# A change to a kernel

A Trainium2 kernel in Tile for eight cores. Each change is traced through the code before it is run; then its result is given, and at the end why.

## The inputs

From the reference program:

~~~python
kernel_name = 'mk_recurrent_d1_jaxref_r4_f56dfe'
_drawn_inputs = setup_float32
def setup_float32(seed: int=0):
    np.random.seed(seed)
    _w = jnp.asarray
    def _L0_attn_setup():
        import jax, jax.numpy as jnp
        import numpy as np
        HEADS = 16
        key = jax.random.key(0)
        ks = jax.random.split(key, 5)
        B, T, D = (2, 512, 512)
        s = 0.02
        return {'x': jax.random.normal(ks[0], (B, T, D), dtype=jnp.float32), 'Wq': jax.random.normal(ks[1], (D, D), dtype=jnp.float32) * s, 'Wk': jax.random.normal(ks[2], (D, D), dtype=jnp.float32) * s, 'Wv': jax.random.normal(ks[3], (D, D), dtype=jnp.float32) * s, 'Wo': jax.random.normal(ks[4], (D, D), dtype=jnp.float32) * s}
    _L0_attn_in = _L0_attn_setup()
    def _L0_ffn_setup():
        import jax, jax.numpy as jnp
        import numpy as np
        LN_EPS = 1e-05
        Q_EPS = 1e-05
        def ternary_quantize(w):
            scale = jnp.mean(jnp.abs(w))
            return jnp.clip(jnp.round(w / (scale + Q_EPS)), -1.0, 1.0)
        def layernorm(x, gamma, beta):
            mu = jnp.mean(x, axis=-1, keepdims=True)
            var = jnp.mean(jnp.square(x - mu), axis=-1, keepdims=True)
            return (x - mu) * jax.lax.rsqrt(var + LN_EPS) * gamma + beta
        key = jax.random.key(0)
        k_x, k_w = jax.random.split(key)
        B, S, D_IN, D_OUT = (4, 512, 512, 512)
        x = jax.random.normal(k_x, (B, S, D_IN), dtype=jnp.float32)
        std = np.sqrt(2.0 / D_OUT).astype(np.float32)
        weight = jax.random.normal(k_w, (D_OUT, D_IN), dtype=jnp.float32) * std
        bias = jnp.zeros((D_OUT,), dtype=jnp.float32)
        ln_gamma = jnp.ones((D_IN,), dtype=jnp.float32)
        ln_beta = jnp.zeros((D_IN,), dtype=jnp.float32)
        return {'x': x, 'weight': weight, 'bias': bias, 'ln_gamma': ln_gamma, 'ln_beta': ln_beta}
    _L0_ffn_in = _L0_ffn_setup()
    _d = {'L0_attn_x': _L0_attn_in['x'], 'L0_attn_Wq': _L0_attn_in['Wq'], 'L0_attn_Wk': _L0_attn_in['Wk'], 'L0_attn_Wv': _L0_attn_in['Wv'], 'L0_attn_Wo': _L0_attn_in['Wo'], 'L0_ffn_weight': _L0_ffn_in['weight'], 'L0_ffn_bias': _L0_ffn_in['bias'], 'L0_ffn_ln_gamma': _L0_ffn_in['ln_gamma'], 'L0_ffn_ln_beta': _L0_ffn_in['ln_beta']}
    _x0 = _d['L0_attn_x']
    _d['L0_attn_x'] = jax.random.normal(jax.random.fold_in(jax.random.key(0), 1), (2, 2048, 512), dtype=_x0.dtype)
    del _x0
    return _d
def setup_float32(seed=0):
    import zlib
    import numpy as np
    out = dict(_drawn_inputs(seed))
    spreads = {'L0_ffn_bias': (0.0, 0.8), 'L0_ffn_ln_gamma': (1.0, 0.6), 'L0_ffn_ln_beta': (0.0, 0.8)}
    factors = {'L0_attn_Wq': 8.0, 'L0_attn_Wk': 8.0}
    for name, (base, spread) in spreads.items():
        noise = np.random.default_rng([zlib.crc32(name.encode()), seed]).standard_normal(out[name].shape)
        drawn = base * np.exp(spread * noise) if base else spread * noise
        out[name] = jnp.asarray(drawn.astype(out[name].dtype))
    for name, factor in factors.items():
        out[name] = (out[name] * factor).astype(out[name].dtype)
    return out
def setup_inputs():
    return {k: jnp.asarray(v).astype(jnp.bfloat16) for k, v in setup_float32(0).items()}
~~~

## The kernel

This version passes the check below.

~~~python
from concourse import bass, mybir
ACT = mybir.ActivationFunctionType
OP = mybir.AluOpType
BF = mybir.dt.bfloat16
F32 = mybir.dt.float32
ENG = mybir.EngineType
N_CORES = 8
GROUPS = [list(range(N_CORES))]
T = 2048
D = 512
P = 128
NT = T // P
DH = 32
CW = 48
VW = 4 * CW
SCALE = 1.0 / (T ** 0.5)
EPS = 1e-5
CHUNKS = [(0, 256), (256, 512), (768, 512), (1280, 512), (1792, 256)]
OWN_TILES = [[0, 4], [1], [2], [3]]
ACT_EVAC = (0, 1)
BG = 0.42
DIRECT = (3, 4)
def input_shard_spec():
    eight = ("core_a", "core_b", "hbm")
    return {
        "L0_attn_x": ("core_a", None, None),
        "L0_attn_Wq": (None, eight),
        "L0_attn_Wk": (None, eight),
        "L0_attn_Wv": (None, eight),
    }
def kernel(tc, ins, outs):
    nc = tc.nc
    x, out = ins["L0_attn_x"], outs[0]
    pid = nc.sync.partition_id()
    grp = nc.sync.snap(pid % 4)
    with (
        tc.sbuf_pool(name="const", bufs=1) as cst,
        tc.sbuf_pool(name="data", bufs=1) as dat,
        tc.sbuf_pool(name="work", bufs=2) as wrk,
        tc.sbuf_pool(name="probs", bufs=10) as prb,
        tc.sbuf_pool(name="gpl", bufs=3) as gpl,
        tc.sbuf_pool(name="hold", bufs=3) as hld,
        tc.psum_pool(name="ps_s", bufs=2) as ps_s,
        tc.psum_pool(name="ps_a", bufs=1) as ps_a,
        tc.psum_pool(name="ps_m", bufs=2) as ps_m,
    ):
        def bank(shape, dt, name):
            return ps_m.tile(shape, dt, name=name, tag="bank")
        def evac(on_act, dst, src):
            if on_act:
                nc.scalar.copy(dst, src)
            else:
                nc.vector.tensor_copy(dst, src)
        def own_of(i):
            k = next(k for k, m in enumerate(OWN_TILES) if i in m)
            r0 = sum(CHUNKS[m][1] // 4 for m in OWN_TILES[k] if m < i)
            return k, r0, CHUNKS[i][1] // 4
        xown = [dat.tile([P, D], BF, name=f"xown{k}") for k in range(4)]
        ends = x[:, :, :].rearrange("o (q r) d -> (o q) r d", r=256)[0:8:7, bass.ds(grp * 64, 64), :]
        nc.sync.dma_start(out=xown[0][:], in_=ends)
        for i in (1, 2, 3):
            t0, w = CHUNKS[i]
            src = x[0:1, t0:t0 + w, :][:, bass.ds(grp * P, P), :].rearrange("o p d -> (o p) d")
            nc.sync.dma_start(out=xown[i][:], in_=src)
        wsb = {}
        for name in ("Wk", "Wq", "Wv"):
            w = cst.tile([P, 4, 64], BF, name=f"w_{name}")
            nc.scalar.dma_start(out=w[:], in_=ins[f"L0_attn_{name}"][:, :].rearrange("(k p) c -> p k c", p=P))
            wsb[name] = w
        fw = cst.tile([P, 4, D], BF, name="fw")
        nc.sync.dma_start(out=fw[:], in_=ins["L0_ffn_weight"][:, :].rearrange("(k p) c -> p k c", p=P))
        wo = cst.tile([P, 4, D], BF, name="wo")
        gb = cst.tile([8, P], BF, name="gb")
        brow = cst.tile([1, D], BF, name="brow")
        def late_loads():
            nc.sync.dma_start(out=gb[0:4, :], in_=ins["L0_ffn_ln_gamma"][:].rearrange("(k p) -> k p", p=P))
            nc.sync.dma_start(out=gb[4:8, :], in_=ins["L0_ffn_ln_beta"][:].rearrange("(k p) -> k p", p=P))
            nc.sync.dma_start(out=brow[:], in_=ins["L0_ffn_bias"][:].rearrange("(o d) -> o d", o=1))
            nc.sync.dma_start(out=wo[:], in_=ins["L0_attn_Wo"][:, :].rearrange("(k p) c -> p k c", p=P))
        half = cst.tile([P, 4], F32, name="half")
        nc.gpsimd.memset(half[:], -0.5)
        idn = cst.tile([P, P], BF, name="idn")
        nc.gpsimd.memset(idn[:], 1.0)
        nc.gpsimd.affine_select(out=idn[:], in_=idn[:], pattern=[[-1, P]], base=0, channel_multiplier=1,
                                compare_op=OP.is_equal, fill=0.0)
        ones = cst.tile([1, P], BF, name="ones")
        nc.vector.memset(ones[:], 1.0)
        warm = cst.tile([1, 1], F32, name="warm")
        nc.scalar.activation(warm[:], half[0:1, 0:1], ACT.Exp)
        V = cst.tile([P, NT, VW], BF, name="V")
        fil = cst.tile([P, D], BF, name="fil")
        nc.vector.memset(fil[:], 0.0)
        hm = cst.tile([P, 2], F32, name="hm")
        nc.gpsimd.memset(hm[:], 0.0)
        for h in range(2):
            for b in range(2):
                nc.gpsimd.memset(hm[64 * b + 32 * h:64 * b + 32 * h + 32, h:h + 1], 1.0)
        ones_f = cst.tile([P, P], F32, name="ones_f")
        hot = cst.tile([P, 80], BF, name="hot")
        ind = cst.tile([64, NT], BF, name="ind")
        def late_constants():
            nc.vector.memset(V[:].rearrange("p j (c e) -> p (j c) e", e=CW)[:, :, DH:CW], 1.0)
            nc.gpsimd.memset(ones_f[:], 1.0)
            nc.gpsimd.memset(hot[:], 0.0)
            nc.gpsimd.memset(hot[:, 15:48:32], 1.0)
            nc.gpsimd.memset(ind[:], 1.0)
            for m in (0, 32):
                d = ind[m:m + 32, :]
                nc.gpsimd.affine_select(out=d, in_=d, pattern=[[-1, NT]], base=-1, channel_multiplier=1,
                                        compare_op=OP.is_ge, fill=0.0)
        def spin(n):
            ps = bank([P, D], F32, "spin")
            for _ in range(n):
                nc.tensor.matmul(ps[:], lhsT=fil[:, 0:P], rhs=fil[:], start=True, stop=True)
        stt = [cst.tile([P, 6], F32, name=f"st{k}") for k in range(4)]
        mv = [cst.tile([P, 2], F32, name=f"mv{k}") for k in range(4)]
        rs = [cst.tile([P, 1], F32, name=f"rs{k}") for k in range(4)]
        xn = [dat.tile([P, D], BF, name=f"xn{k}") for k in range(4)]
        xoT = [dat.tile([P, 4, P], BF, name=f"xoT{k}") for k in range(4)]
        def stats(k):
            nc.vector.bn_stats(stt[k][:], xown[k][:])
            nc.vector.bn_aggr(mv[k][:], stt[k][:])
            nc.vector.tensor_scalar_add(rs[k][:], mv[k][:, 1:2], EPS)
            nc.gpsimd.tensor_tensor(rs[k][:], rs[k][:], half[:, 0:1], op=OP.pow)
        def norm(k):
            nc.vector.tensor_scalar(xn[k][:], xown[k][:], mv[k][:, 0:1], rs[k][:, 0:1], OP.subtract, OP.mult)
        def tr_own(k):
            tp = bank([P, 4, P], BF, "tp")
            for d in range(4):
                nc.tensor.transpose(tp[:, d, :], xn[k][:, d * P:(d + 1) * P], idn[:])
            yield 0.3
            evac(True, xoT[k][:], tp[:])
        xg = [dat.tile([P, N_CORES, 4, w // 4], BF, name=f"xg{i}") for i, (t0, w) in enumerate(CHUNKS)]
        def share(i):
            k, r0, n = own_of(i)
            with tc.collective(replica_groups=GROUPS, shared_outs=[xg[i][:]], sems=1) as cc:
                (s,) = cc.sems
                inc = cc.remote_dma_broadcast_einops(xg[i][:], xoT[k][:, :, r0:r0 + n], remote_sem=s,
                                                     repeat="R p k f -> S p R k f")
                cc.wait_inc(s, inc, acquire=[xg[i][:]])
        qT, kT = {}, {}
        def proj_kq(i, name):
            t0, w = CHUNKS[i]
            ps = bank([P, 4, w // 4], F32, "proj")
            for k in range(4):
                for b in range(2):
                    nc.tensor.matmul(ps[64 * b:64 * b + 64, :, :], lhsT=wsb[name][:, k, :],
                                     rhs=xg[i][:, 4 * b:4 * b + 4, k, :], start=k == 0, stop=k == 3,
                                     tile_position=(0, 64 * b), skip_group_check=True)
                yield w * 0.00055
            src = ps[:].rearrange("p g f -> p (g f)")
            if name == "Wk":
                kT[i] = dat.tile([P, w], BF, name=f"k{i}")
                evac(i in ACT_EVAC, kT[i][:], src)
            else:
                qT[i] = [dat.tile([P, w], BF, name=f"q{i}{h}") for h in range(2)]
                for h in range(2):
                    nc.vector.tensor_scalar(qT[i][h][:], src, hm[:, h:h + 1], None, OP.mult)
        def proj_v(i, part=0):
            t0, w = CHUNKS[i]
            n = w // 4
            per = P // n
            ps = bank([P, 2, 2, 64], F32, "vps")
            for a in range(2):
                for b in range(2):
                    for k in range(4):
                        for u in range(per):
                            g = (2 * part + a) * per + u
                            nc.tensor.matmul(ps[u * n:(u + 1) * n, a, b, :], lhsT=xg[i][:, 4 * b + g, k, :],
                                             rhs=wsb["Wv"][:, k, :], start=k == 0, stop=k == 3,
                                             tile_position=(0, u * n), skip_group_check=True)
                    yield 0.16
            j = t0 // P + 2 * part
            dst = V[:, j:j + 2, :].rearrange("p j (c e) -> p (j c) e", e=CW)[:, :, 0:DH]
            nc.vector.tensor_scalar_mul(dst, ps[:].rearrange("p a b (h e) -> p (a b h) e", e=DH), 0.5)
        def key_tile(j):
            for i, (t0, w) in enumerate(CHUNKS):
                if t0 <= j * P < t0 + w:
                    return i, (j * P - t0) // P
        mine = [dat.tile([P, 2, w], BF, name=f"mine{i}") for i, (t0, w) in enumerate(CHUNKS)]
        acc, probs, held, onorm = {}, {}, {}, {}
        def make_bins(i):
            t0, w = CHUNKS[i]
            segs = [(j, max(0, j * P - t0), w - max(0, j * P - t0)) for j in range((t0 + w) // P)]
            first = segs[:1]
            diag = [s for s in segs[1:] if s[0] * P >= t0]
            full = [s for s in segs[1:] if s[0] * P < t0]
            bins = []
            for s in first + diag + full:
                for b in bins:
                    if sum(q[2] for q in b) + s[2] <= 512:
                        b.append(s)
                        break
                else:
                    bins.append([s])
            return bins
        BINS = [make_bins(i) for i in range(len(CHUNKS))]
        def scores(i, q, h):
            t0, w = CHUNKS[i]
            b = BINS[i][q]
            sc = ps_s.tile([P, 2, 512], F32, name="sc")
            at = 0
            for (j, off, n) in b:
                kp, ka = key_tile(j)
                for c in range(2):
                    r = slice(64 * c, 64 * c + 64)
                    nc.tensor.matmul(sc[:, c, at:at + n], lhsT=kT[kp][r, ka * P:(ka + 1) * P],
                                     rhs=qT[i][h][r, off:off + n], start=True, stop=True, tile_position=(64 * c, 0))
                at += n
            pt = prb.tile([P, 2, 512], BF, name="pt")
            nc.scalar.activation(pt[:, :, 0:at], sc[:, :, 0:at], ACT.Exp, scale=SCALE)
            at = 0
            for (j, off, n) in b:
                if j * P >= t0:
                    d = pt[:, :, at:at + P]
                    nc.gpsimd.affine_select(out=d, in_=d, pattern=[[0, 2], [1, P]], base=0,
                                            channel_multiplier=-1, compare_op=OP.is_ge, fill=1.0)
                at += n
            probs[i, q, h] = pt
        def masked(dst, i, a, start):
            j = CHUNKS[i][0] // P + a
            nc.tensor.matmul(dst, lhsT=ind[:, j:j + 1].broadcast_to([64, P]), rhs=vtot[:], start=start, stop=True,
                             skip_group_check=True)
        def values(i, q, h):
            t0, w = CHUNKS[i]
            b = BINS[i][q]
            nb = w // 256
            first = q == 0 and h == 0
            last = q == len(BINS[i]) - 1 and h == 1
            if first:
                acc[i] = ps_a.tile([P, 2, 512], F32, name="acc")
            pt = probs.pop((i, q, h))
            if last and i in DIRECT:
                for a in range(w // P):
                    masked(acc[i][:, a // 2, (a % 2) * VW:(a % 2 + 1) * VW], i, a, False)
            fresh = set(range(nb)) if first else set()
            at = 0
            for z, (j, off, n) in enumerate(b):
                for bt in range(2):
                    c = 2 * bt + h
                    for a in range(off // P, w // P):
                        c0 = (a % 2) * VW + c * CW
                        s0 = at + a * P - off
                        nc.tensor.matmul(acc[i][:, a // 2, c0:c0 + CW], lhsT=pt[:, bt, s0:s0 + P],
                                         rhs=V[:, j, c * CW:(c + 1) * CW], start=a // 2 in fresh,
                                         stop=last and z == len(b) - 1, skip_group_check=True)
                        fresh.discard(a // 2)
                at += n
            if last:
                if i in DIRECT:
                    normalise(i, acc.pop(i)[:, 0:nb, 0:2 * VW])
                else:
                    hd = hld.tile([P, 2, 2 * VW], F32, name="held")
                    nc.vector.tensor_copy(hd[:, 0:nb, :], acc.pop(i)[:, 0:nb, 0:2 * VW])
                    held[i] = hd
        def add_masked(i):
            nb = CHUNKS[i][1] // 256
            h = held.pop(i)
            for z in range(nb):
                ps = bank([P, 2 * VW], F32, "mps")
                for a in range(2):
                    masked(ps[:, a * VW:(a + 1) * VW], i, 2 * z + a, True)
                yield 0.2
                nc.vector.tensor_tensor(h[:, z, :], h[:, z, :], ps[:], OP.add)
            normalise(i, h[:, 0:nb, :])
        def normalise(i, src):
            t0, w = CHUNKS[i]
            nb = w // 256
            s = src.rearrange("p z (c e) -> p z c e", e=CW)
            rec = wrk.tile([P, 2, 8], F32, name="rec")
            nc.vector.reciprocal(rec[:, 0:nb, :].unsqueeze(3), s[:, :, :, DH:DH + 1])
            o = wrk.tile([P, 4, 2, 2, 64], BF, name="o")
            for z in range(nb):
                ot = o[:, 2 * z:2 * z + 2, :, :, :].rearrange("p a b u e -> p (a b) u e")
                nc.vector.tensor_tensor(ot[:, :, 0, :].rearrange("p c (h e) -> p c h e", e=DH),
                                        s[:, z, :, 0:DH].rearrange("p (c h) e -> p c h e", h=2),
                                        rec[:, z, :].rearrange("p (c h) -> p c h", h=2).unsqueeze(3)
                                        .broadcast_to([P, 4, 2, DH]), OP.mult)
            oo = o[:, 0:w // P, :, :, :].rearrange("p a b u e -> p (a b) u e")
            nc.vector.tensor_copy(oo[:, :, 1, :], oo[:, :, 0, :])
            onorm[i] = o
        recvs = {}
        def swap(i):
            t0, w = CHUNKS[i]
            n = w // 4
            o = onorm.pop(i)
            tp = bank([P, 2, w], BF, "tp")
            for a in range(w // P):
                for b in range(2):
                    nc.tensor.transpose(tp[:, b, a * P:(a + 1) * P], o[:, a, b, :, :].rearrange("p u e -> p (u e)"), idn[:])
                yield 0.16
            nc.vector.tensor_copy(mine[i][:], tp[:])
            recv = dat.tile([P, N_CORES, n], BF, name=f"recv{i}")
            with tc.collective(replica_groups=GROUPS, shared_outs=[recv[:]], sems=1) as cc:
                (s,) = cc.sems
                send = mine[i][:].rearrange("p b (g f) -> p (b g) f", f=n)
                inc = cc.remote_dma_broadcast_einops(recv[:], send, remote_sem=s, rearrange="R p S f -> S p R f")
                cc.wait_inc(s, inc, acquire=[recv[:]])
            recvs[i] = recv
        vtot = cst.tile([64, VW], BF, name="vtot")
        def tile_sums():
            ps = bank([64, VW], F32, "vs")
            for j in range(NT):
                nc.tensor.matmul(ps[:], lhsT=hot[:, 15 - j:79 - j], rhs=V[:, j, :], start=j == 0, stop=j == NT - 1)
                if j % 4 == 3:
                    yield 0.4
            nc.vector.tensor_copy(vtot[:], ps[:])
            nc.vector.tensor_tensor(vtot[32:64, :], ps[32:64, :], vtot[32:64, :], OP.subtract)
        wqT = cst.tile([P, 4, D], BF, name="wqT")
        wgT = cst.tile([P, 4, D], BF, name="wgT")
        gbT = cst.tile([P, 8], F32, name="gbT")
        betaB = cst.tile([P, 4, P], BF, name="betaB")
        bias2 = cst.tile([P, D], F32, name="bias2")
        wqn = cst.tile([P, 4, D], BF, name="wqn")
        tot = cst.tile([P, 1], F32, name="tot")
        cc2 = cst.tile([P, 4], F32, name="cc2")
        fwf = fw[:].rearrange("p k c -> p (k c)")
        def weight_sum():
            junk = cst.tile([P, 4 * D], BF, name="junk")
            nc.scalar.activation(junk[:], fwf, ACT.Abs, accum_out=tot[:])
        def quantize():
            ps = bank([P, 1], F32, "totp")
            nc.tensor.matmul(ps[:], lhsT=ones_f[:], rhs=tot[:], start=True, stop=True)
            tg = bank([P, 8], BF, "tg")
            nc.tensor.transpose(tg[:], gb[:], idn[0:8, 0:8])
            yield 0.2
            thr = cst.tile([P, 2], F32, name="thr")
            c = 0.5 / (D * D)
            nc.vector.tensor_scalar(thr[:, 0:1], ps[:], c, 0.5 * EPS, OP.mult, OP.add)
            nc.vector.tensor_scalar(thr[:, 1:2], ps[:], -c, -0.5 * EPS, OP.mult, OP.add)
            lo = cst.tile([P, 4 * D], BF, name="lo")
            nc.vector.tensor_scalar(lo[:], fwf, thr[:, 1:2], None, OP.is_lt)
            wqf = wqn[:].rearrange("p k c -> p (k c)")
            nc.vector.tensor_scalar(wqf, fwf, thr[:, 0:1], None, OP.is_gt)
            nc.vector.tensor_tensor(wqf, wqf, lo[:], OP.subtract)
            nc.vector.tensor_copy(gbT[:], tg[:])
            nc.vector.tensor_copy(betaB[:], gbT[:, 4:8].unsqueeze(2).broadcast_to([P, 4, P]))
            den = cst.tile([P, 4], F32, name="den2")
            for k in range(4):
                nc.vector.tensor_scalar(den[:, k:k + 1], mv[k][:, 1:2], 1.0 + EPS, EPS * EPS, OP.mult, OP.add)
            nc.vector.reciprocal(den[:], den[:])
            for k in range(4):
                nc.vector.scalar_tensor_tensor(cc2[:, k:k + 1], mv[k][:, 1:2], EPS, den[:, k:k + 1],
                                               op0=OP.add, op1=OP.mult)
            root = cst.tile([P, 4], F32, name="root")
            nc.gpsimd.memset(root[:], 0.5)
            nc.gpsimd.tensor_tensor(cc2[:], cc2[:], root[:], op=OP.pow)
        def quant_tr(k0):
            tp = bank([P, 2, D], BF, "tp")
            for k in range(2):
                for a in range(4):
                    nc.tensor.transpose(tp[:, k, a * P:(a + 1) * P], wqn[:, a, (k0 + k) * P:(k0 + k + 1) * P], idn[:])
                yield 0.3
            nc.vector.tensor_copy(wqT[:, k0:k0 + 2, :], tp[:])
            for k in range(k0, k0 + 2):
                nc.vector.tensor_scalar(wgT[:, k, :], wqT[:, k, :], gbT[:, k:k + 1], None, OP.mult)
        def gate_bias():
            ps = bank([P, D], F32, "bps")
            nc.tensor.matmul(ps[:], lhsT=ones[:], rhs=brow[:], start=True, stop=False)
            for k in range(4):
                nc.tensor.matmul(ps[:], lhsT=betaB[:, k, :], rhs=wqT[:, k, :], start=False, stop=k == 3)
                yield 0.27
            nc.vector.tensor_copy(bias2[:], ps[:])
        gate = [cst.tile([P, D], F32, name=f"gate{k}") for k in range(4)]
        def make_gate(a):
            ps = bank([P, D], F32, "hps")
            for k in range(4):
                nc.tensor.matmul(ps[:], lhsT=xoT[a][:, k, :], rhs=wgT[:, k, :], start=k == 0, stop=k == 3)
                yield 0.27
            h = wrk.tile([P, D], F32, name="h")
            nc.vector.scalar_tensor_tensor(h[:], ps[:], cc2[:, a:a + 1], bias2[:], op0=OP.mult, op1=OP.add)
            th = wrk.tile([P, D], F32, name="th")
            nc.scalar.activation(th[:], h[:], ACT.Tanh, scale=0.5)
            nc.vector.scalar_tensor_tensor(gate[a][:], th[:], 1.0, h[:], op0=OP.add, op1=OP.mult)
        def deliver(i):
            t0, w = CHUNKS[i]
            own, r0, n = own_of(i)
            rows = slice(r0, r0 + n)
            recv = recvs.pop(i)
            ps = [bank([P, D], F32, "ops") for u in range(2)]
            for k in range(4):
                for u in range(2):
                    r = slice(64 * u, 64 * u + 64)
                    nc.tensor.matmul(ps[u][rows, :], lhsT=recv[r, 2 * k + u, :], rhs=wo[r, k, :], start=k == 0,
                                     stop=k == 3, tile_position=(64 * u, r0), skip_group_check=True)
                yield 0.27
            sg = wrk.tile([P, D], F32, name="sg")
            nc.vector.tensor_copy(sg[rows, :], ps[0][rows, :])
            nc.vector.tensor_tensor(sg[rows, :], ps[1][rows, :], sg[rows, :], OP.add)
            nc.vector.tensor_tensor(sg[rows, :], sg[rows, :], gate[own][rows, :], OP.mult)
            fin = wrk.tile([P, D], BF, name="fin")
            nc.vector.tensor_tensor(fin[rows, :], sg[rows, :], xown[own][rows, :], OP.add)
            got = gpl.tile([P, N_CORES, D], BF, name="got")
            with tc.collective(replica_groups=GROUPS, shared_outs=[got[rows, :, :]], sems=1) as cc:
                (s,) = cc.sems
                inc = cc.remote_dma_broadcast_einops(got[rows, :, :], fin[rows, :], remote_sem=s,
                                                     repeat="R p f -> S p R f")
                cc.wait_inc(s, inc, acquire=[got[rows, :, :]])
            for b in range(2):
                dst = out[b, t0:t0 + w, :].rearrange("(g i) d -> i g d", g=4)
                nc.sync.dma_start(out=dst, in_=got[rows, 4 * b:4 * b + 4, :])
        order = [(i, q) for i in range(len(CHUNKS)) for q in range(len(BINS[i]))]
        u0 = [2 * order.index((i, 0)) for i in range(len(CHUNKS))]
        tasks, done, state = [], set(), {"now": 0, "budget": 0.0, "cur": None}
        def task(name, at, f, *a):
            tasks.append((name, at, f, a))
        def call(f):
            f()
            return iter(())
        def step():
            if state["cur"] is None:
                for t in tasks:
                    if t[1] <= state["now"]:
                        tasks.remove(t)
                        state["cur"] = (t[0], t[2](*t[3]))
                        break
                else:
                    return False
            name, gen = state["cur"]
            try:
                state["budget"] -= next(gen)
            except StopIteration:
                done.add(name)
                state["cur"] = None
            return True
        def background():
            state["budget"] = min(state["budget"] + BG, BG)
            while state["budget"] > 0 and step():
                pass
        def finished(*names):
            for n in names:
                while n not in done:
                    if state["cur"] is None:
                        t = next(t for t in tasks if t[0] == n)
                        tasks.remove(t)
                        state["cur"] = (t[0], t[2](*t[3]))
                    step()
        def run(*gens):
            for g in gens:
                for _ in g:
                    pass
        task("v1", 2, proj_v, 1, 0)
        task("v1b", 2, proj_v, 1, 1)
        task("g1", 2, make_gate, 1)
        task("k2", 2, proj_kq, 2, "Wk")
        task("q2", 2, proj_kq, 2, "Wq")
        task("v2", 2, proj_v, 2, 0)
        task("v2b", 2, proj_v, 2, 1)
        task("g2", u0[2], make_gate, 2)
        task("g3", u0[2], make_gate, 3)
        task("k3", u0[2] + 2, proj_kq, 3, "Wk")
        task("q3", u0[2] + 2, proj_kq, 3, "Wq")
        task("v3", u0[2] + 2, proj_v, 3, 0)
        task("v3b", u0[2] + 2, proj_v, 3, 1)
        task("v4", u0[2] + 2, proj_v, 4)
        task("sums", u0[2] + 15, tile_sums)
        task("m0", u0[3], add_masked, 0)
        task("m1", u0[3], add_masked, 1)
        task("m2", u0[3] + 2, add_masked, 2)
        task("s0", u0[3] + 2, swap, 0)
        task("s1", u0[3] + 3, swap, 1)
        task("s2", u0[3] + 4, swap, 2)
        task("k4", u0[3] + 4, proj_kq, 4, "Wk")
        task("q4", u0[3] + 4, proj_kq, 4, "Wq")
        task("d0", u0[3] + 12, deliver, 0)
        task("d1", u0[3] + 14, deliver, 1)
        task("d2", u0[3] + 19, deliver, 2)
        task("s3", u0[4] + 3, swap, 3)
        task("d3", u0[4] + 8, deliver, 3)
        with tc.manual_schedule(engines={ENG.PE, ENG.DVE, ENG.Activation}):
            spin(10)
            stats(0)
            stats(1)
            norm(0)
            run(tr_own(0))
            share(0)
            norm(1)
            run(tr_own(1))
            share(1)
            stats(2)
            stats(3)
            weight_sum()
            spin(3)
            late_constants()
            run(proj_kq(0, "Wk"), proj_kq(0, "Wq"))
            late_loads()
            norm(2)
            norm(3)
            for z, (i, q) in enumerate(order):
                for h in range(2):
                    state["now"] = 2 * z + h
                    if q == 0 and h == 0 and i > 1:
                        finished(f"k{i}", f"q{i}")
                    scores(i, q, h)
                    background()
                    if z == 0 and h == 1:
                        run(proj_v(0), tr_own(2))
                        share(2)
                        run(tr_own(3))
                        share(3)
                        share(4)
                        run(quantize(), quant_tr(0), quant_tr(2))
                        run(proj_kq(1, "Wk"), proj_kq(1, "Wq"), gate_bias(), make_gate(0))
                    if z:
                        pi, pq = order[z - 1]
                        if pi and any(j * P >= CHUNKS[pi][0] for j, _, _ in BINS[pi][pq]):
                            finished(*(n for n in (f"v{pi}", f"v{pi}b") if (n, pi) != ("v4b", 4)))
                        if pi in DIRECT and pq == len(BINS[pi]) - 1:
                            finished("sums")
                        values(pi, pq, h)
            for h in range(2):
                values(*order[-1], h)
            finished(*(t[0] for t in list(tasks)))
            run(swap(4), deliver(4))
~~~

## The check

Each version is built for the chip and then run in the instruction-level simulator with its race detector on. The run must end, and the outputs must be finite and agree with the reference within bounds. A version can fail by a data race, a semaphore race, a deadlock, NaN or inf, wrong values, a read of memory that it has not written, or a refusal by the build. The simulator fills memory that was never written with NaN and refuses most reads of bytes that still belong to an earlier tile. Tile gives a tile its slot at its first write; tiles of one tag take their slots in the order in which the code first writes them, while other ready work may be reordered; a deadlock over slots is found when the kernel is built. The race detector takes semaphore waits and drains, with what follows from them, as order. Queue order serves between TensorE's matmuls and transposes, except in the row-tile case below; on another engine it does not order a compute instruction's write after an earlier compute instruction's read, whatever the distance. It also counts as data races, when nothing orders them, two engines on one PSUM bank and 32-partition quadrant, reads included; two matmuls from different row tiles of one tiling mode into one bank and quadrant; and two Pool instructions in which different Q7 cores both read or both write the same 16 partitions, the cores being counted from each operand's start partition. A wait on an engine's compute instruction covers its earlier compute instructions. Most reads of SBUF or PSUM bytes last written under another tensor's name are refused, padding included.

## Change 1, to the kernel above

~~~diff
--- before.py
+++ after.py
@@ -37,8 +37,7 @@
         tc.sbuf_pool(name="const", bufs=1) as cst,
         tc.sbuf_pool(name="data", bufs=1) as dat,
         tc.sbuf_pool(name="work", bufs=2) as wrk,
-        tc.sbuf_pool(name="probs", bufs=10) as prb,
-        tc.sbuf_pool(name="gpl", bufs=3) as gpl,
+        tc.sbuf_pool(name="probs", bufs=12) as prb,
         tc.sbuf_pool(name="hold", bufs=3) as hld,
         tc.psum_pool(name="ps_s", bufs=2) as ps_s,
         tc.psum_pool(name="ps_a", bufs=1) as ps_a,
@@ -130,14 +129,15 @@
                 nc.tensor.transpose(tp[:, d, :], xn[k][:, d * P:(d + 1) * P], idn[:])
             yield 0.3
             evac(True, xoT[k][:], tp[:])
+        def send(dst, src, **pattern):
+            cc, sems = link
+            sem = sems.pop(0)
+            inc = cc.remote_dma_broadcast_einops(dst, src, remote_sem=sem, **pattern)
+            cc.wait_inc(sem, inc, acquire=[dst])
         xg = [dat.tile([P, N_CORES, 4, w // 4], BF, name=f"xg{i}") for i, (t0, w) in enumerate(CHUNKS)]
         def share(i):
             k, r0, n = own_of(i)
-            with tc.collective(replica_groups=GROUPS, shared_outs=[xg[i][:]], sems=1) as cc:
-                (s,) = cc.sems
-                inc = cc.remote_dma_broadcast_einops(xg[i][:], xoT[k][:, :, r0:r0 + n], remote_sem=s,
-                                                     repeat="R p k f -> S p R k f")
-                cc.wait_inc(s, inc, acquire=[xg[i][:]])
+            send(xg[i][:], xoT[k][:, :, r0:r0 + n], repeat="R p k f -> S p R k f")
         qT, kT = {}, {}
         def proj_kq(i, name):
             t0, w = CHUNKS[i]
@@ -155,7 +155,10 @@
             else:
                 qT[i] = [dat.tile([P, w], BF, name=f"q{i}{h}") for h in range(2)]
                 for h in range(2):
-                    nc.vector.tensor_scalar(qT[i][h][:], src, hm[:, h:h + 1], None, OP.mult)
+                    if h == 0 and i in ACT_EVAC:
+                        nc.scalar.activation(qT[i][h][:], src, ACT.Copy, scale=hm[:, h:h + 1])
+                    else:
+                        nc.vector.tensor_scalar(qT[i][h][:], src, hm[:, h:h + 1], None, OP.mult)
         def proj_v(i, part=0):
             t0, w = CHUNKS[i]
             n = w // 4
@@ -279,7 +282,8 @@
             oo = o[:, 0:w // P, :, :, :].rearrange("p a b u e -> p (a b) u e")
             nc.vector.tensor_copy(oo[:, :, 1, :], oo[:, :, 0, :])
             onorm[i] = o
-        recvs = {}
+        recvs = [dat.tile([P, N_CORES, w // 4], BF, name=f"recv{i}") for i, (t0, w) in enumerate(CHUNKS)]
+        gots = [dat.tile([P, N_CORES, D], BF, name=f"got{k}") for k in range(4)]
         def swap(i):
             t0, w = CHUNKS[i]
             n = w // 4
@@ -290,13 +294,7 @@
                     nc.tensor.transpose(tp[:, b, a * P:(a + 1) * P], o[:, a, b, :, :].rearrange("p u e -> p (u e)"), idn[:])
                 yield 0.16
             nc.vector.tensor_copy(mine[i][:], tp[:])
-            recv = dat.tile([P, N_CORES, n], BF, name=f"recv{i}")
-            with tc.collective(replica_groups=GROUPS, shared_outs=[recv[:]], sems=1) as cc:
-                (s,) = cc.sems
-                send = mine[i][:].rearrange("p b (g f) -> p (b g) f", f=n)
-                inc = cc.remote_dma_broadcast_einops(recv[:], send, remote_sem=s, rearrange="R p S f -> S p R f")
-                cc.wait_inc(s, inc, acquire=[recv[:]])
-            recvs[i] = recv
+            send(recvs[i][:], mine[i][:].rearrange("p b (g f) -> p (b g) f", f=n), rearrange="R p S f -> S p R f")
         vtot = cst.tile([64, VW], BF, name="vtot")
         def tile_sums():
             ps = bank([64, VW], F32, "vs")
@@ -316,14 +314,10 @@
         cc2 = cst.tile([P, 4], F32, name="cc2")
         fwf = fw[:].rearrange("p k c -> p (k c)")
         def weight_sum():
-            junk = cst.tile([P, 4 * D], BF, name="junk")
-            nc.scalar.activation(junk[:], fwf, ACT.Abs, accum_out=tot[:])
+            nc.scalar.activation(wqn[:].rearrange("p k c -> p (k c)"), fwf, ACT.Abs, accum_out=tot[:])
         def quantize():
             ps = bank([P, 1], F32, "totp")
             nc.tensor.matmul(ps[:], lhsT=ones_f[:], rhs=tot[:], start=True, stop=True)
-            tg = bank([P, 8], BF, "tg")
-            nc.tensor.transpose(tg[:], gb[:], idn[0:8, 0:8])
-            yield 0.2
             thr = cst.tile([P, 2], F32, name="thr")
             c = 0.5 / (D * D)
             nc.vector.tensor_scalar(thr[:, 0:1], ps[:], c, 0.5 * EPS, OP.mult, OP.add)
@@ -333,6 +327,10 @@
             wqf = wqn[:].rearrange("p k c -> p (k c)")
             nc.vector.tensor_scalar(wqf, fwf, thr[:, 0:1], None, OP.is_gt)
             nc.vector.tensor_tensor(wqf, wqf, lo[:], OP.subtract)
+        def gate_terms():
+            tg = bank([P, 8], BF, "tg")
+            nc.tensor.transpose(tg[:], gb[:], idn[0:8, 0:8])
+            yield 0.1
             nc.vector.tensor_copy(gbT[:], tg[:])
             nc.vector.tensor_copy(betaB[:], gbT[:, 4:8].unsqueeze(2).broadcast_to([P, 4, P]))
             den = cst.tile([P, 4], F32, name="den2")
@@ -352,8 +350,6 @@
                     nc.tensor.transpose(tp[:, k, a * P:(a + 1) * P], wqn[:, a, (k0 + k) * P:(k0 + k + 1) * P], idn[:])
                 yield 0.3
             nc.vector.tensor_copy(wqT[:, k0:k0 + 2, :], tp[:])
-            for k in range(k0, k0 + 2):
-                nc.vector.tensor_scalar(wgT[:, k, :], wqT[:, k, :], gbT[:, k:k + 1], None, OP.mult)
         def gate_bias():
             ps = bank([P, D], F32, "bps")
             nc.tensor.matmul(ps[:], lhsT=ones[:], rhs=brow[:], start=True, stop=False)
@@ -361,6 +357,8 @@
                 nc.tensor.matmul(ps[:], lhsT=betaB[:, k, :], rhs=wqT[:, k, :], start=False, stop=k == 3)
                 yield 0.27
             nc.vector.tensor_copy(bias2[:], ps[:])
+            for k in range(4):
+                nc.vector.tensor_scalar(wgT[:, k, :], wqT[:, k, :], gbT[:, k:k + 1], None, OP.mult)
         gate = [cst.tile([P, D], F32, name=f"gate{k}") for k in range(4)]
         def make_gate(a):
             ps = bank([P, D], F32, "hps")
@@ -376,7 +374,7 @@
             t0, w = CHUNKS[i]
             own, r0, n = own_of(i)
             rows = slice(r0, r0 + n)
-            recv = recvs.pop(i)
+            recv, got = recvs[i], gots[own]
             ps = [bank([P, D], F32, "ops") for u in range(2)]
             for k in range(4):
                 for u in range(2):
@@ -390,12 +388,7 @@
             nc.vector.tensor_tensor(sg[rows, :], sg[rows, :], gate[own][rows, :], OP.mult)
             fin = wrk.tile([P, D], BF, name="fin")
             nc.vector.tensor_tensor(fin[rows, :], sg[rows, :], xown[own][rows, :], OP.add)
-            got = gpl.tile([P, N_CORES, D], BF, name="got")
-            with tc.collective(replica_groups=GROUPS, shared_outs=[got[rows, :, :]], sems=1) as cc:
-                (s,) = cc.sems
-                inc = cc.remote_dma_broadcast_einops(got[rows, :, :], fin[rows, :], remote_sem=s,
-                                                     repeat="R p f -> S p R f")
-                cc.wait_inc(s, inc, acquire=[got[rows, :, :]])
+            send(got[rows, :, :], fin[rows, :], repeat="R p f -> S p R f")
             for b in range(2):
                 dst = out[b, t0:t0 + w, :].rearrange("(g i) d -> i g d", g=4)
                 nc.sync.dma_start(out=dst, in_=got[rows, 4 * b:4 * b + 4, :])
@@ -439,35 +432,57 @@
             for g in gens:
                 for _ in g:
                     pass
-        task("v1", 2, proj_v, 1, 0)
-        task("v1b", 2, proj_v, 1, 1)
-        task("g1", 2, make_gate, 1)
         task("k2", 2, proj_kq, 2, "Wk")
         task("q2", 2, proj_kq, 2, "Wq")
+        task("gt", 2, gate_terms)
         task("v2", 2, proj_v, 2, 0)
         task("v2b", 2, proj_v, 2, 1)
+        task("gb", u0[2], gate_bias)
+        task("g0", u0[2], make_gate, 0)
+        task("g1", u0[2] + 2, make_gate, 1)
+        task("k3", u0[2] + 4, proj_kq, 3, "Wk")
+        task("q3", u0[2] + 4, proj_kq, 3, "Wq")
         task("g2", u0[2], make_gate, 2)
         task("g3", u0[2], make_gate, 3)
-        task("k3", u0[2] + 2, proj_kq, 3, "Wk")
-        task("q3", u0[2] + 2, proj_kq, 3, "Wq")
         task("v3", u0[2] + 2, proj_v, 3, 0)
         task("v3b", u0[2] + 2, proj_v, 3, 1)
-        task("v4", u0[2] + 2, proj_v, 4)
-        task("sums", u0[2] + 15, tile_sums)
-        task("m0", u0[3], add_masked, 0)
-        task("m1", u0[3], add_masked, 1)
-        task("m2", u0[3] + 2, add_masked, 2)
-        task("s0", u0[3] + 2, swap, 0)
-        task("s1", u0[3] + 3, swap, 1)
-        task("s2", u0[3] + 4, swap, 2)
-        task("k4", u0[3] + 4, proj_kq, 4, "Wk")
-        task("q4", u0[3] + 4, proj_kq, 4, "Wq")
-        task("d0", u0[3] + 12, deliver, 0)
-        task("d1", u0[3] + 14, deliver, 1)
-        task("d2", u0[3] + 19, deliver, 2)
-        task("s3", u0[4] + 3, swap, 3)
-        task("d3", u0[4] + 8, deliver, 3)
-        with tc.manual_schedule(engines={ENG.PE, ENG.DVE, ENG.Activation}):
+        task("v4", u0[3], proj_v, 4)
+        task("sums", u0[3] + 1, tile_sums)
+        task("k4", u0[3] + 2, proj_kq, 4, "Wk")
+        task("m0", u0[3] + 5, add_masked, 0)
+        task("m1", u0[3] + 6, add_masked, 1)
+        task("s0", u0[3] + 8, swap, 0)
+        task("m2", u0[3] + 8, add_masked, 2)
+        task("s1", u0[3] + 9, swap, 1)
+        task("s2", u0[3] + 11, swap, 2)
+        task("q4", u0[3] + 12, proj_kq, 4, "Wq")
+        task("d0", u0[3] + 14, deliver, 0)
+        task("d1", u0[3] + 16, deliver, 1)
+        task("d2", u0[3] + 20, deliver, 2)
+        task("s3", u0[4] + 6, swap, 3)
+        task("d3", u0[4] + 10, deliver, 3)
+        queue = []
+        def drain(keep):
+            for _ in range(2):
+                if len(queue) <= keep:
+                    return
+                i, q, h = queue[0]
+                if (q, h) == (0, 0):
+                    if i and len(queue) < keep + 3 and state["now"] < 2 * len(order):
+                        return
+                if i and q == 0 and h == 0:
+                    finished(*(n for n in (f"v{i}", f"v{i}b") if any(t[0] == n for t in tasks) or
+                               state["cur"] and state["cur"][0] == n))
+                if i in DIRECT and q == len(BINS[i]) - 1:
+                    finished("sums")
+                values(*queue.pop(0))
+        link = [None, None]
+        shared = [t[:] for t in (*xg, *recvs, *gots)]
+        with (
+            tc.manual_schedule(engines={ENG.PE, ENG.DVE, ENG.Activation, ENG.Pool}),
+            tc.collective(replica_groups=GROUPS, shared_outs=shared, sems=15) as cc,
+        ):
+            link[:] = cc, list(cc.sems)
             spin(10)
             stats(0)
             stats(1)
@@ -479,36 +494,33 @@
             share(1)
             stats(2)
             stats(3)
+            norm(2)
+            run(tr_own(2))
+            share(2)
+            norm(3)
+            run(tr_own(3))
+            share(3)
+            share(4)
             weight_sum()
-            spin(3)
+            spin(2)
             late_constants()
+            quantize()
             run(proj_kq(0, "Wk"), proj_kq(0, "Wq"))
             late_loads()
-            norm(2)
-            norm(3)
             for z, (i, q) in enumerate(order):
                 for h in range(2):
                     state["now"] = 2 * z + h
                     if q == 0 and h == 0 and i > 1:
                         finished(f"k{i}", f"q{i}")
                     scores(i, q, h)
+                    queue.append((i, q, h))
                     background()
                     if z == 0 and h == 1:
-                        run(proj_v(0), tr_own(2))
-                        share(2)
-                        run(tr_own(3))
-                        share(3)
-                        share(4)
-                        run(quantize(), quant_tr(0), quant_tr(2))
-                        run(proj_kq(1, "Wk"), proj_kq(1, "Wq"), gate_bias(), make_gate(0))
-                    if z:
-                        pi, pq = order[z - 1]
-                        if pi and any(j * P >= CHUNKS[pi][0] for j, _, _ in BINS[pi][pq]):
-                            finished(*(n for n in (f"v{pi}", f"v{pi}b") if (n, pi) != ("v4b", 4)))
-                        if pi in DIRECT and pq == len(BINS[pi]) - 1:
-                            finished("sums")
-                        values(pi, pq, h)
-            for h in range(2):
-                values(*order[-1], h)
+                        run(proj_v(0), quant_tr(0), quant_tr(2), proj_kq(1, "Wk"), proj_kq(1, "Wq"),
+                            proj_v(1, 0), proj_v(1, 1))
+                    drain(4)
+            state["now"] += 1
             finished(*(t[0] for t in list(tasks)))
+            while queue:
+                drain(0)
             run(swap(4), deliver(4))
~~~

### Trace

1. Hunks in order.
   - `prb` goes from 10 to 12 slots, and pool `gpl` is removed.
   - `send` takes a semaphore from `link`. `share` uses it into `xg`.
   - In `proj_kq`, head 0 of chunks 0 and 1 is written by ScalarE from the "bank" PSUM tile.
   - `recvs` and `gots` become fixed tiles. `swap` and `deliver` use them.
   - `weight_sum` writes its junk into `wqn`. `quantize` loses its transpose part, which becomes `gate_terms`. `wgT` moves into `gate_bias`.
   - The task table is rewritten, and `queue`/`drain` delays `values`.
   - One collective with 15 semaphores wraps everything, and Pool joins the manual schedule.
   - Shares 2 and 3, `quantize` and `proj_v(1, ...)` run earlier.

2. Semaphores. The calls of `send` are 5 in `share`, 5 in `swap` (0 to 3 and 4) and 5 in `deliver`, so 15 for `sems=15`. Each `sems.pop(0)` gives a fresh one, so no wait can be met by another exchange's increment.

3. Do the removed collective blocks leave a landing buffer written twice? The five `xg` and five `recvs` are each received once. `got0` is shared by chunks 0 and 4: `own_of(0)` gives rows 0:64 and `own_of(4)` gives rows 64:128. The output DMA of deliver 0 reads 0:64 only, so a peer's late write to 64:128 does not touch it. The other `gots` serve one chunk each. All are in `shared`, and each read follows `cc.wait_inc(sem, inc, acquire=[dst])`.

4. Source reuse: `fin` has two slots, so deliver 2 rewrites deliver 0's source. The order must come from the tracked read by the remote DMA. The internals of that call are not printed, so this stays as residual risk. `xoT` and `mine` are written once.

5. ScalarE copy: `nc.scalar.activation(qT[i][h][:], src, ACT.Copy, scale=hm[:, h:h + 1])` reads PSUM and takes an fp32 `[P,1]` scale. The Trainium skill's page on ScalarE activation tables allows per-partition scale pointers and PSUM operands. `hm` is filled on Pool earlier. The VectorE read of the same bank for head 1 would be a bank conflict if unordered. Both go through one tensor `ps`, and Tile serialises two engines on one bank within a tensor, so ScalarE and VectorE take turns.

6. Bins. Chunk 0 has 1. Chunk 1 has j0, j2, j3+j5, j4, j1, which is 5. Chunk 2 has 9, chunk 3 has 13. Chunk 4 has j0+j14, j15+j1 and six pairs, which is 8. The total is 36, so there are 72 units and `u0` = 0, 2, 12, 30, 56.

7. `drain(4)` by hand. At now=4 the length is 5 and (0,0,0) goes; at 5 (0,0,1) goes and `held[0]` exists. At 6 and 7 the head is (1,0,0) with length 5 and 6, so it returns. At 8 the length is 7 and two go; at 9 the length is 6 and two go. From then on unit n is consumed at n+4. Chunk 1 ends at 15, chunk 2 at 33, chunk 3 at 59. At most 7 `pt` tiles are alive against 12 slots. After the loop four remain, and `drain(0)` removes them; no head is (i,0,0), so no endless return.

8. Are task inputs present? `m0` starts no earlier than 35 and `m2` no earlier than 38, while `held[2]` exists from 33. `step` takes the first eligible name in list order, so `sums` (31) precedes `m0`, and `v3`, `v3b`, `v4` precede `sums`. `s3` starts at 62 or later and `onorm[3]` exists at 59. `gt` precedes `gb`, which writes `wgT` and `bias2` before `g0`. `gb` (the tile) and `brow` are loaded by `late_loads` before the loop.

9. Does a backlog break the two `o` slots? An order that is enough: swap 0 before `normalise(2)`, swap 1 before `normalise(3)`, swap 2 before `normalise(4)`. The list has m0, m1, s0, m2, so the first holds. Costs against 0.42 per unit from now=12: gb, g0, g1 3.24; k3, q3 2.25; g2, g3 2.16; v3, v3b 1.28; v4 0.64; sums 1.6; k4 0.56; m0, m1, s0, m2, s1 1.96. That is 13.7, about 33 units, so s1 ends near 45, ahead of 59. s2 follows near 47. Three `held` tiles fit three slots.

10. Could a half-run generator be lost at the end, since `finished(*(t[0] for t in list(tasks)))` names only unstarted tasks? d2 ends near 55 and s3 by 63. d3 starts at 66: budget 0.42, two yields of 0.27; at 67 two more; at 68 the budget is 0.18 and the generator ends. Nothing is pending at 71.

11. V reads: `drain` calls `finished` for v{i} and v{i}b at (i,0,0). v0, v1 and v1b run at now=1, before any `values`. Sums is forced for chunks 3 and 4 before their last bins, so `masked` finds `vtot` written.

12. Early block. `quantize()` now has no yield, so a plain call runs it. `ones_f` is set in `late_constants` just before, and `tot` comes from `weight_sum`. The Abs output in `wqn` is overwritten by `is_gt` before `quant_tr` reads, a tracked write after write. `norm(2)` and `norm(3)` follow `stats`, and `xoT` is written before each share.

13. Pool in program order: each send precedes its own wait, all cores run the same order, and no send needs a later Pool instruction. The `pow` of `stats(3)` precedes share 2. PSUM: 4 + 2 + 2 = 8 banks; generators do not interleave, as `finished` completes `cur` first.

14. Space in bytes per partition: const about 48100; data 12288 + 32768 + 4096 + 8192 + 8192 + 8192 + 32768 = 106496; work 18560; probs 24576; hold 9216. The sum is about 206950 against about 212800, so it fits by nearly 6 KB.

15. Weighing: no printed line gives a fault. The riskiest new access is the remote writing into `got0` twice under one collective, closed by disjoint rows 0:64 and 64:128 and a semaphore each. What remains open is the unprinted tracking of `fin` and the long collective around compute. The forecast is a pass.

Verdict before the run: it passes the check (chance of passing: 75 in 100).

### Result

The version passed the check.

## Why change 1 passed

A near version read memory that it had not written, or went out of bounds:

~~~text
concourse.bass_interp.WorkerFailure: Worker process crashed during simulation: 1 (exit code 1), 2 (exit code 1), 3 (exit code 1), 4 (exit code 1), 5 (exit code 1), 6 (exit code 1), 7 (exit code 1), 8 (exit code 1)
Worker 1 raised RuntimeError: Attempt to read data for sbuf tensor gbT_202 (id: 69) accessed memory that's uninitialized
(The other workers' errors are in this exception's `raised`, and on stderr.)
~~~

From that version to this one:

~~~diff
--- before.py
+++ after.py
@@ -351,6 +351,4 @@
                 yield 0.3
             nc.vector.tensor_copy(wqT[:, k0:k0 + 2, :], tp[:])
-            for k in range(k0, k0 + 2):
-                nc.vector.tensor_scalar(wgT[:, k, :], wqT[:, k, :], gbT[:, k:k + 1], None, OP.mult)
         def gate_bias():
             ps = bank([P, D], F32, "bps")
@@ -360,4 +358,6 @@
                 yield 0.27
             nc.vector.tensor_copy(bias2[:], ps[:])
+            for k in range(4):
+                nc.vector.tensor_scalar(wgT[:, k, :], wqT[:, k, :], gbT[:, k:k + 1], None, OP.mult)
         gate = [cst.tile([P, D], F32, name=f"gate{k}") for k in range(4)]
         def make_gate(a):
~~~

The place most easily broken is the first read of `gbT`. `gate_terms` alone writes it, with `nc.vector.tensor_copy(gbT[:], tg[:])`, and it is now a background task, `task("gt", 2, gate_terms)`. `step` takes only tasks with `t[1] <= state["now"]`, so it cannot start before unit 2.

The near version still had the `wgT` multiply by `gbT[:, k:k + 1]` inside `quant_tr`. The loop calls `quant_tr(0), quant_tr(2)` directly at `z == 0 and h == 1`, which is unit 1. VectorE was therefore given the read before any write of `gbT` had been issued. The message names this buffer: `gbT_202` "accessed memory that's uninitialized".

In the passing version the multiply stands at the end of `gate_bias`, task `gb`, at `u0[2]` = 12. `gt` is earlier in the list with threshold 2, and `step` finishes one task before choosing the next, so the write is issued first. `betaB`, also written in `gate_terms`, is read there too. `make_gate` comes after `gb`.

Before the change, `quantize()` wrote `gbT` and ran ahead of `quant_tr(0)` in the same `run`. The deciding rule, that a read needs an earlier write in the code as issued, comes from the check and the message.

On a chip. No chip run of this version is shown, and a pass in the simulator leaves that open.

The trace in hindsight. The forecast was right. Step 8 decided it with "`gt` precedes `gb`", though it never named `gbT` or the multiply taken out of `quant_tr`.

Step 7 is false in "From then on unit n is consumed at n+4". The return for a head `(i, 0, 0)` recurs in each later chunk: unit 12 has length 5 at 16 and 6 at 17, so units 12 and 13 go at 18, and 14 and 15 at 19. The quoted chunk ends (15, 33, 59) and the maximum of 7 live `pt` tiles still hold.

The bins, the 15 sends and the byte total recount correctly. Step 4 rested on unprinted tracking of `fin`. The pass settles that doubt, and the one about the long collective, for the simulator only.

To carry over. When part of a helper that ran inline becomes a scheduled task, list every reader of what it writes and compare the earliest unit of the task with the unit of each reader, directly called helpers included.
